# A change to a kernel

A Trainium2 kernel in raw Bass. Each change is traced through the code before it is run; then its result is given, and at the end why.

## The inputs

From the reference program:

~~~python
kernel_name = 'mk_audio_tower_d1_tok_aud1d512_r4_2ed2b3'
~~~

The reference program's inputs, by name, type and shape:

~~~text
x: float32 [64, 5000]
L0_tok_weight: float32 [16, 5000, 128]
L0_tok_bias: float32 [16, 128]
L0_tok_mask: float32 [5000, 128]
L0_attn_W_dq: float32 [128, 64]
L0_attn_W_uq: float32 [64, 128]
L0_attn_W_qr: float32 [64, 16]
L0_attn_W_dkv: float32 [128, 85]
L0_attn_W_ukv: float32 [85, 256]
L0_attn_W_kr: float32 [128, 16]
L0_attn_W_o: float32 [128, 128]
L0_attn_q_ln_g: float32 [64]
L0_attn_q_ln_b: float32 [64]
L0_attn_kv_ln_g: float32 [85]
L0_attn_kv_ln_b: float32 [85]
L0_ffn_gate_w: float32 [64, 128]
L0_ffn_w1: float32 [64, 128, 64]
L0_ffn_w3: float32 [64, 128, 64]
L0_ffn_w2: float32 [64, 64, 128]
L0_ffn_sw1: float32 [128, 128]
L0_ffn_sw3: float32 [128, 128]
L0_ffn_sw2: float32 [128, 128]
~~~

## The kernel

This version passes the check below. Parts that the changes do not touch are left out, as marked.

~~~python
import math
from contextlib import ExitStack
from itertools import islice
import numpy as np
import concourse.bass as bass
from concourse import mybir
ALU = mybir.AluOpType
ACT = mybir.ActivationFunctionType
AX = mybir.AxisListType
F32 = mybir.dt.float32
BF16 = mybir.dt.bfloat16
U32 = mybir.dt.uint32
I32 = mybir.dt.int32
P = 128
B, S, G, D = 64, 16, 5000, 128
NCH = 2 * B * (S // 2) // P
GC = G // P
GREM = G - GC * P
UC = GC // 3
UNITS = 6
RING = 2 * UNITS
NH, DH, R = 8, 16, 2
DK = DH + R
QP, KVP, RD = D // 2, 2 * D // 3, D // 8
E, H = 64, 64
SLOTS, SLOTS2 = 64, 32
NCH1 = 5
DIRECT = NCH - 2
ROWS = (E * SLOTS, E * SLOTS2)
PAIRS = E // 2
PG = 4
GROUPS1, GROUPS = ROWS[0] // (PG * P), sum(ROWS) // (PG * P)
ROUTE_SCALE = 2.5
CAP = 256
GATHERED_EARLY = 4
WREM = 16
LEAD = 3
SCATTERED = {4: (0,), 5: (1,), 6: (2, 3), 7: (4,)}
HELD = 4
POOL_SHARE = (3, 3)
VECTOR_SHARE = (2, 1, 1, 1, 1)
EPS = 1e-5
NEG = -3.0e38
SCALE = 1.0 / math.sqrt(DK)
FAR = 100000.0
C_ID, C_IOTA, C_COS, C_SIN, C_PAR, C_W = 0, 128, 192, 208, 224, 226
C_QKV = 2 * P
M_BEFORE, M_UPTO, M_SAME, M_W = 0, P, 2 * P, 3 * P
def EXPERTS(g):
    slots = SLOTS if g < GROUPS1 else SLOTS2
    count = PG * P // slots
    return (g if g < GROUPS1 else g - GROUPS1) * count, count, slots
def X_BANK(i):
    return (0, 3, 4, 6, 0)[i]
def T_BANK(g):
    return 2 if g < GROUPS1 else (0, 2)[g % 2]
def U_BANK(g):
    return 5 if g == 1 else 1 if g < GROUPS1 else (1, 5)[g % 2]
def M_BANK(g):
# ... lines 60 to 65 stand in the diff
    return (5, 7, 2)[t]
def SPLIT(t):
    return HELD + (2, 2, 4)[t]
def QUARTER(t, n):
# ... lines 70 to 76 stand in the diff
    c[:, C_IOTA:C_IOTA + E] = np.arange(E)
    c[:, C_COS:C_COS + S] = np.cos(np.arange(S))
    c[:, C_SIN:C_SIN + S] = np.sin(np.arange(S))
    c[:, C_PAR:C_PAR + 2] = np.arange(P)[:, None] // SLOTS == np.arange(2)[None]
    return c
def order_masks():
    half, batch = np.arange(P) // B, np.arange(P) % B
    m = np.zeros((P, M_W), np.float32)
    m[:, M_BEFORE:M_BEFORE + P] = batch[:, None] < batch[None, :]
    m[:, M_UPTO:M_UPTO + P] = batch[:, None] <= batch[None, :]
    m[:, M_SAME:M_SAME + P] = batch[:, None] * 2 + half[:, None] < batch[None, :] * 2 + half[None, :]
    return m
def tower_kernel(nc, x, tok_w, tok_b, tok_mask, W_dq, W_uq, W_qr, W_dkv, W_ukv, W_kr, W_o,
                 q_ln_g, q_ln_b, kv_ln_g, kv_ln_b, gate_w, w1, w3, w2, sw1, sw3, sw2, consts, masks, out):
    with ExitStack() as ctx:
        def sb(name, shape, dt=F32):
            return ctx.enter_context(nc.sbuf_tensor(name, shape, dt))
        def sem(name):
# ... lines 95 to 97 left out
        bank = [ctx.enter_context(nc.psum_tensor(f"bank{i}", [P, 512], F32)) for i in range(8)]
        ring = sb("ring", [P, RING * UC * D])
        mask = sb("mask", [P, GC * D])
# ... lines 101 to 116 left out
        half = sb("half", [P, 2])
# ... lines 118 to 121 left out
        xfT = sb("xfT", [P, NCH * P])
# ... lines 123 to 125 left out
        warm = sb("warm", [P, 1])
# ... lines 127 to 141 left out
        wts = sb("wts", [P, NCH, 2])
        msel = sb("msel", [P, NCH, E], BF16)
        flag = sb("flag", [P, 2])
        flag_i = sb("flag_i", [P, 1], I32)
        rank = sb("rank", [P, 2])
        slot = sb("slot", [P, NCH, 2])
        s_idx = sb("scatter_index", [P, NCH, 2], U32)
        g_idx = sb("gather_index", [P, NCH, 2], U32)
        wrem = w2p[0:GREM + 1, 0:S, :]
        def ring_view(a, n):
            return ring[:, a:a + n]
        xs = ring_view(0, sum(ROWS) * D // P).rearrange("p (i d) -> p i d", d=D)
        ys = ring_view(6144, sum(ROWS) * D // P).rearrange("p (i d) -> p i d", d=D)
        yg = ring_view(12288, 2 * NCH * D).rearrange("p (i d) -> p i d", d=D)
        xsT = [ring_view(14336 + 512 * i, 512) for i in range(2)]
        hT = [ring_view(15360 + 512 * i, 512) for i in range(2)]
        sil = [ring_view(16384 + 256 * i, 256).rearrange("p (i h) -> p i h", h=H) for i in range(2)]
        sw13 = ring_view(16896, 2 * D).rearrange("p (a d) -> p a d", a=2)
# ... lines 160 to 166 stand in the diff
        wo, gw, mrem = hres[:, NCH - 1, :], hres[:, NCH - 2, :], hres[:, NCH - 3, :]
        xn = qkn[:, 0:D]
        rjunk = prod[:, 0:2 * E].rearrange("p (k e) -> p k e", k=2)
        m_in = ring_view(0, M_W)
        m_bf = ring_view(512, M_W // 2).bitcast(BF16)
        sel_bf = ring_view(1024, NCH * E // 2).bitcast(BF16).rearrange("p (j e) -> p j e", e=E)
        pick = ring_view(1536, E)
        gates = ring_view(2048, NCH * E).rearrange("p (j e) -> p j e", e=E)
        f_sil = ring_view(3072, 2 * H).rearrange("p (a h) -> p a h", h=H)
        f_mid = ring_view(3328, 2 * H)
        f_midT = ring_view(3584, P)
        def far(j):
            return bank[A_BANK(j)][:, 2 * P:2 * P + 2]
        def raw(j):
            return bank[A_BANK(j)][:, 0:(2 * j + 2) * NH]
        def o_raw(j):
            return bank[A_BANK(j)][:, P:P + D]
        more = [bank[1][:, 0:2 * D], bank[1][:, 2 * D:4 * D], bank[4][:]]
# ... lines 185 to 193 left out
        s_xs = [sem(f"xs_in{i}") for i in range(GROUPS // 2)]
# ... lines 195 to 211 left out
        s_sel, s_rank, s_slot, s_scat = (sem("selected"), sem("ranked"), sem("slots"),
                                                  [sem("scattered_1"), sem("scattered_2")])
        s_top, s_exp, s_gidx = sem("top2"), sem("top2_exp"), sem("gather_slots")
        s_sh1, s_ssil, s_shs, s_sh2, s_shared = (sem("shared_up"), sem("shared_silu"), sem("shared_mid"),
                                                 sem("shared_down"), sem("shared_added"))
        s_t1, s_xsT, s_m1, s_sil, s_hm, s_t2, s_hT, s_m2, s_ys = (
            sem("xs_transposed"), sem("xsT_copied"), sem("up"), sem("silu"), sem("mid"), sem("mid_transposed"),
            sem("midT_copied"), sem("down"), sem("y_copied"))
        s_hmz = sem("mid_zeroed")
# ... lines 221 to 228 left out
        s_dve, s_pool = sem("vector_chain"), sem("gpsimd_chain")
# ... lines 230 to 239 left out
        def _(sp):
            for j in range(NCH):
                for q in range(UNITS):
                    t, par = q // 2, q % 2
                    if j == 0 and par == 0:
                        sp.dma_start(mask[:, t * UC * D:(t + 1) * UC * D],
# ... lines 246 to 277 left out
            load_w2(0, (WREM, H), (0, PAIRS))
            load_w2(0, (0, WREM), (S, PAIRS))
            def load_slots(r, i):
                t = 8 * i - (PG * GROUPS1 if r else 0)
                sp.dma_start(xs[:, 8 * i:8 * i + 8, :],
                             xs_dram[r][P * t:P * (t + 8), :].rearrange("(i p) d -> p i d", p=P)).then_inc(s_xs[i], 16)
            def store_group(g):
                r, t = (0, PG * g) if g < GROUPS1 else (1, PG * (g - GROUPS1))
                sp.wait_ge(s_ys, g + 1)
                sp.dma_start(ys_dram[r][P * t:P * (t + PG), :].rearrange("(i p) d -> p i d", p=P),
                             ys[:, PG * g:PG * g + PG, :]).then_inc(s_yout[r], 16)
            sp.wait_ge(s_tok, 3 * (NCH - 1))
            sp.wait_ge(s_scat[0], 16 * 2 * NCH1)
            for i in range(GROUPS1 // 2):
                load_slots(0, i)
            sp.wait_ge(s_tok, 3 * NCH)
            load_w2(0, (0, WREM), (0, S))
            sp.dma_start(sw13[:, 0, :], sw1).then_inc(s_sw, 16)
            sp.dma_start(sw13[:, 1, :], sw3).then_inc(s_sw, 16)
            sp.dma_start(sw2s, sw2).then_inc(s_sw, 16)
            for g in range(GROUPS1):
                store_group(g)
            sp.wait_ge(s_scat[1], 16 * 2 * (NCH - NCH1))
            for i in range(GROUPS1 // 2, GROUPS // 2):
                load_slots(1, i)
            for g in range(GROUPS1, GROUPS):
                store_group(g)
            def write_out():
                for i in range(NCH // 2):
                    sp.wait_ge(s_fin, 2 * i + 2)
                    for par in range(2):
                        sp.dma_start(out[:, 4 * i + par:4 * i + 4:2, :],
                                     fin[64 * par:64 * par + 64, 2 * i:2 * i + 2, :]).then_inc(s_out, 16)
            write_out()
            sp.wait_ge(s_out, 16 * NCH)
            full = sp.value_load(flag_i[0:1, 0:1], min_val=0, max_val=1)
            with sp.If(full == 1):
                sp.wait_ge(s_yout[0], 16 * GROUPS1)
                sp.dma_start(m_in, masks).then_inc(s_fm, 16)
                sp.wait_ge(s_facc, 1 + NCH * PAIRS)
                for par in range(2):
                    sp.dma_start(out[:, par::2, :], fin[64 * par:64 * par + 64]).then_inc(s_out, 16)
                sp.wait_ge(s_out, 16 * (NCH + 2))
        @block.gpsimd
        def _(pool):
            pool.memset(half[:], -0.5).then_inc(s_pool, 1)
# ... lines 324 to 327 left out
            pool.wait_ge(s_pool, 1)
            def root(s_var, n, a, b, s_rstd):
                pool.wait_ge(s_var, n)
                pool.tensor_tensor(rstd[:, a:b], mv[:, a:b, 1], half[:, 0:b - a], ALU.pow).then_inc(s_rstd, 1)
            pieces = iter([(j, q) for j in range(NCH) for q in range(UNITS)])
            def mask_pieces(n):
                for j, q in islice(pieces, n):
# ... lines 335 to 338 left out
                    pool.tensor_tensor(unit(j, q, SPLIT(q // 2), UC), unit(j, q, SPLIT(q // 2), UC), mask[:, (m + SPLIT(q // 2)) * D:(m + UC) * D],
                                       ALU.mult).then_inc(s_pmask, 1)
# ... lines 341 to 344 left out
            def root_h2(j):
                root(s_var_h2, j + 1, 3, 4, s_rstd_h2)
            def scatter(j):
                if j == 0:
                    pool.wait_ge(s_zero[0], 32)
                if j == NCH1:
                    pool.wait_ge(s_zero[1], 16)
                pool.wait_ge(s_slot, j + 1)
                for k in range(2):
                    pool.indirect_dma_start(
                        out=xs_dram[j // NCH1], out_offset=bass.IndirectOffsetOnAxis(ap=s_idx[:, j, k:k + 1], axis=0),
                        in_=xf[:, j, :], in_offset=None, bounds_check=ROWS[j // NCH1] - 1, oob_is_err=False).then_inc(s_scat[j // NCH1], 16)
            for c in range(NCH):
                b, d = c - 2, c - 3
                mask_pieces(POOL_SHARE[0])
                if d >= 0:
                    root_h2(d)
                if b >= 0:
                    root_qk(b)
                mask_pieces(POOL_SHARE[1])
                if c >= 1:
                    root_h(c - 1)
                for j in SCATTERED.get(c, ()):
                    scatter(j)
            def mid(g):
                pool.wait_ge(s_sil, g + 1)
                if g >= 2:
                    pool.wait_ge(s_t2, g - 1)
                pool.tensor_tensor(hm[g % 2].rearrange("p i (a h) -> p i a h", a=2),
                                   sil[g % 2].rearrange("p i (a h) -> p i a h", a=1).to_broadcast([P, PG, 2, H]),
                                   gt[g % 2].rearrange("p i (a h) -> p i a h", a=2), ALU.mult).then_inc(s_hm, 1)
# ... lines 376 to 383 stand in the diff
            root_h2(NCH - 3)
            mid(0)
            mid(1)
# ... lines 387 to 400 stand in the diff
                    pool.indirect_dma_start(
                        out=yg[:, 2 * j + k, :], out_offset=None, in_=ys_dram[r],
                        in_offset=bass.IndirectOffsetOnAxis(ap=g_idx[:, j, k:k + 1], axis=0),
                        bounds_check=ROWS[r] - 1, oob_is_err=False).then_inc(s_yg[j], 16)
            pool.wait_ge(s_gidx, 2)
            pool.wait_ge(s_yout[0], 16 * GROUPS1)
            for j in range(GATHERED_EARLY):
                gather(j)
            pool.wait_ge(s_ys, GROUPS)
            for j in range(GATHERED_EARLY, NCH1):
                gather(j)
            pool.wait_ge(s_yout[1], 16 * (GROUPS - GROUPS1))
            for j in range(NCH1, NCH):
                gather(j)
        @block.scalar
        def _(act):
            act.dma_start(cst[:], consts).then_inc(s_cst, 16)
            def hold_mask(t):
                act.wait_ge(s_mask[t], 16)
                act.copy(bank[MASK_BANK(t)][:], mask[:, t * UC * D:(t * UC + HELD) * D]).then_inc(s_held, 1)
# ... lines 421 to 430 left out
            for t in range(3):
                last = act.copy(more[t], mask[:, (t * UC + HELD) * D:(t * UC + SPLIT(t)) * D])
            last.then_inc(s_held, 1)
# ... lines 434 to 447 left out
            def norm_xf(j):
                act.wait_ge(s_rstd_h2, j + 1)
                norm(xf[:, j, :], hres[:, j, :], 1).then_inc(s_xf, 1)
# ... lines 451 to 475 left out
            def probs(j):
                n = 2 * j + 2
                act.wait_ge(s_sc, j + 1)
                act.activation(raw(j), sc[:, 0:n * NH], ACT.Exp, scale=SCALE).then_inc(s_p, 1)
            def copy_oT(j):
                act.wait_ge(s_oT, j + 1)
                act.copy(oT[:], bank[A_BANK(j)][:, 0:P]).then_inc(s_oTs, 1)
            def copy_xfT(j):
                act.wait_ge(s_xfT, j + 1)
                act.copy(xfT[:, P * j:P * j + P], bank[A_BANK(j)][:, 256:384]).then_inc(s_xfTs, 1)
            for c in range(NCH):
# ... lines 487 to 502 left out
                if d >= 0:
                    copy_oT(d)
                if b >= 0:
                    copy_xnT(b)
                if d >= 0:
                    norm_xf(d)
                    copy_xfT(d)
                if b >= 0:
                    copy_qkv(b)
                if c == NCH - 1:
                    norm_h(a)
                    copy_xnT(a)
                if b >= 0:
                    probs(b)
                if 0 <= a < NCH - 2:
                    norm_h(a)
            def copy_xsT(g):
                act.wait_ge(s_t1, g + 1)
                if g >= 2:
                    act.wait_ge(s_m1, g - 1)
                act.copy(xsT[g % 2], bank[T_BANK(g)][:]).then_inc(s_xsT, 1)
            def silu(g):
                act.wait_ge(s_m1, g + 1)
# ... lines 526 to 532 stand in the diff
                act.activation(sil[g % 2], both[:, :, 0:H], ACT.Silu).then_inc(s_sil, 1)
            def copy_midT(g):
                act.wait_ge(s_t2, g + 1)
                if g >= 2:
                    act.wait_ge(s_m2, g - 1)
                act.copy(hT[g % 2], bank[M_BANK(g)][:]).then_inc(s_hT, 1)
            def copy_y(g):
                act.wait_ge(s_m2, g + 1)
                act.copy(ys[:, PG * g:PG * g + PG, :], bank[Y_BANK(g)][:].rearrange("p (i d) -> p i d", d=D)).then_inc(s_ys, 1)
            def silu_shared(i):
# ... lines 543 to 549 stand in the diff
            j, k, l = NCH - 3, NCH - 2, NCH - 1
            keep_h(l)
            score_exp(0, NCH1)
            turned_qk(k)
            norm_h(l)
            heads_k(k)
            copy_oT(j)
            heads_v(k)
            copy_xsT(0)
            copy_xnT(l)
            copy_xsT(1)
            probs(k)
            silu(0)
            turned_qk(l)
            norm_xf(j)
            silu(1)
            copy_xsT(2)
            copy_xfT(j)
# ... lines 568 to 611 stand in the diff
                if g + 2 < GROUPS:
                    copy_xsT(g + 2)
                if GROUPS1 < g <= GROUPS:
# ... lines 615 to 620 stand in the diff
            full = act.value_load(flag_i[0:1, 0:1], min_val=0, max_val=1)
            with act.If(full == 1):
                with act.Fori(0, PAIRS) as i:
                    for j in range(NCH):
                        act.wait_ge(s_f1, i * NCH + (j + 1))
                        act.activation(f_sil, bank[0][:, 0:4 * H].rearrange("p (a f) -> p a f", a=2)[:, :, 0:H],
                                       ACT.Silu).then_inc(s_fsil, 1)
                        act.wait_ge(s_ft, i * NCH + (j + 1))
                        act.copy(f_midT, bank[1][:, 0:P]).then_inc(s_fT, 1)
        @block.tensor
        def _(pe):
            pe.wait_ge(s_cst, 16)
            pe.wait_ge(s_x, 16)
            for c in range(GC):
                if c == 32:
                    pe.wait_ge(s_xTs, 1)
                last = pe.transpose(bank[X_BANK(c // 8)][:, (c % 8) * B:(c % 8 + 1) * B], xst[:, c:GC * P:GC], ident[0:B, 0:B])
                if c % 8 == 7:
                    last.then_inc(s_xTp, 1)
            pe.transpose(bank[X_BANK(4)][0:GREM, 448:512], xst[:, GC * P:G], ident[0:B, 0:B]).then_inc(s_xTp, 1)
            pe.wait_ge(s_xTs, 6)
            def sum_genes(j, n):
# ... lines 643 to 647 left out
                elif n % 4 == 2:
# ... lines 649 to 651 left out
                for c in range(a, b):
                    for par in range(2):
                        last = pe.matmul(bank[0][64 * par:64 * par + 64, 0:D], xT[:, (UC * t + c) * B:(UC * t + c + 1) * B],
                                         unit(j, 2 * t + par, c, c + 1), start=(t == 0 and c == 0), stop=False)
                if n == 11:
# ... lines 657 to 659 left out
                    for par in range(2):
                        last = pe.matmul(bank[0][64 * par:64 * par + 64, 0:D], xrem[0:GREM + 1, :],
                                         wrem[:, 2 * j + par, :], start=False, stop=True)
                if n % 4 == 3:
                    last.then_inc(s_tok, 1)
# ... lines 665 to 678 left out
            def qkv(j):
# ... lines 680 to 689 left out
                for par in range(2):
                    for hf in range(2):
                        last = pe.matmul(bank[3][64 * hf:64 * hf + 64, D * par:D * par + D],
                                         ckvT[0:KVP, 64 * par:64 * par + 64], wukv[0:KVP, 0:D], start=True, stop=True)
                last.then_inc(s_qkv, 1)
            def values(j):
                pe.wait_ge(s_kv, 2 * j + 1)
                for par in range(2):
                    for hf in range(2):
                        last = pe.matmul(bank[3][64 * hf:64 * hf + 64, D * par:D * par + D],
                                         ckvT[0:KVP, 64 * par:64 * par + 64], wukv[0:KVP, D:2 * D], start=True, stop=True)
                last.then_inc(s_v, 1)
            def turn_o(j):
                pe.wait_ge(s_o, j + 1)
                if 1 <= j < NCH - 2:
                    pe.wait_ge(s_slot, j)
                pe.transpose(bank[A_BANK(j)][:, 0:P], o[:], ident).then_inc(s_oT, 1)
            def attend(j):
                pe.wait_ge(s_oTs, j + 1)
                pe.matmul(bank[A_BANK(j)][:, P:P + D], oT[:], woT[:], start=True, stop=True).then_inc(s_att, 1)
            def turn_xf(j):
                pe.wait_ge(s_xf, j + 1)
                pe.transpose(bank[A_BANK(j)][:, 256:384], xf[:, j, :], ident).then_inc(s_xfT, 1)
            def gate(j):
                pe.wait_ge(s_xfTs, j + 1)
                pe.matmul(bank[A_BANK(j)][:, 384:384 + E], xfT[:, P * j:P * j + P], gwT[:], start=True, stop=True).then_inc(s_gate, 1)
            def rank_tokens(j):
                pe.wait_ge(s_sel, j + 1)
                pe.wait_ge(s_top, j + 1)
                first = 0 if j < NCH1 else NCH1
                last = pe.matmul(bank[A_BANK(j)][:, 448:448 + E], ltri[:], msel[:, j], start=True, stop=(j == first))
                for i in range(first, j):
                    last = pe.matmul(bank[A_BANK(j)][:, 448:448 + E], ones[:], msel[:, i], start=False, stop=(i == j - 1))
                last.then_inc(s_rank, 1)
            for c in range(NCH):
# ... lines 725 to 735 left out
                if attend_d:
                    turn_o(d)
# ... lines 738 to 740 left out
                if attend_d:
                    attend(d)
# ... lines 743 to 746 left out
                if attend_d:
                    turn_xf(d)
# ... lines 749 to 751 left out
                if attend_d:
                    gate(d)
                if project_b:
                    qkv(b)
                if attend_d:
                    rank_tokens(d)
                sum_genes(c, 5)
                if project_b:
                    values(b)
                for n in range(6, 12):
                    sum_genes(c, n)
                    if c == NCH - 1 and n == 10:
                        turn_xn(c - 1)
                if c == NCH - 1:
                    project(c - 1)
            def turn_xs(g):
                if g % 2 == 0:
                    pe.wait_ge(s_xs[g // 2], 16)
                if g >= 1:
                    pe.wait_ge(s_xsT, g if g <= GROUPS1 else g - 1)
                for i in range(PG):
                    last = pe.transpose(bank[T_BANK(g)][:, i * P:(i + 1) * P], xs[:, PG * g + i, :], ident)
                last.then_inc(s_t1, 1)
            def up(g):
                first, count, slots = EXPERTS(g)
# ... lines 777 to 788 stand in the diff
                                     xsT[g % 2][:, l * slots:(l + 1) * slots],
                                     w13[:, first + l].rearrange("p a h -> p (a h)"), start=True, stop=True)
                last.then_inc(s_m1, 1)
            def turn_mid(g):
                pe.wait_ge(s_hm, g + 1)
                if g >= 1:
                    pe.wait_ge(s_hT, g if g <= GROUPS1 else g - 1)
                if g == GROUPS1:
                    pe.wait_ge(s_kv, 2 * NCH)
                for i in range(PG):
                    last = pe.transpose(bank[M_BANK(g)][:, i * P:(i + 1) * P], hm[MID_TILE(g)][:, i, :], ident)
                last.then_inc(s_t2, 1)
            def down(g):
                first, count, slots = EXPERTS(g)
# ... lines 803 to 810 stand in the diff
                    pe.wait_ge(s_flag, 1)
                for n in range(count // 2):
                    row, tile = 2 * n * slots % P, 2 * n * slots // P
                    last = pe.matmul(bank[Y_BANK(g)][row:row + 2 * slots, tile * D:(tile + 1) * D],
# ... lines 815 to 833 stand in the diff
            qkv(k)
            turn_o(j)
            values(k)
            turn_xs(0)
            attend(j)
            turn_xn(l)
            turn_xs(1)
            project(l)
            up(0)
            up(1)
            turn_qk(l)
            turn_xs(2)
            qkv(l)
            turn_xf(j)
# ... lines 848 to 858 stand in the diff
            rank_tokens(j)
            up(3)
# ... lines 861 to 897 stand in the diff
                if GROUPS1 < g <= GROUPS:
                    turn_mid(g - 1)
                if g >= GROUPS1 + 2:
# ... lines 901 to 907 stand in the diff
                pe.wait_ge(s_ys, GROUPS)
                for j in range(NCH):
                    if j >= 1:
                        pe.wait_ge(s_fgate, j)
                    for i in range(NCH):
                        m = M_UPTO if i < j else M_SAME if i == j else M_BEFORE
                        last = pe.matmul(bank[6][:, 0:E], m_bf[:, m:m + P], sel_bf[:, i, :], start=(i == 0), stop=(i == NCH - 1))
                    last.then_inc(s_fpos, 1)
                with pe.Fori(0, PAIRS) as i:
                    for j in range(NCH):
                        pe.wait_ge(s_facc, i * NCH + (j + 1))
                        pe.matmul(bank[0][:, 0:4 * H], xfT[:, P * j:P * j + P],
                                  w13[:].rearrange("p e a h -> p (e a h)")[:, bass.ds(i * (4 * H), 4 * H)],
                                  start=True, stop=True).then_inc(s_f1, 1)
                        pe.wait_ge(s_fmid, i * NCH + (j + 1))
                        pe.transpose(bank[1][:, 0:P], f_mid, ident).then_inc(s_ft, 1)
                        pe.wait_ge(s_fT, i * NCH + (j + 1))
# ... lines 925 to 927 left out
        def _(dve):
# ... lines 929 to 939 left out
            def turn_rope():
                dve.wait_ge(s_cst, 16)
                dve.wait_ge(s_pw, 64)
                for n, w, wr in ((P, wkr, 0), (QP, wqr, 1)):
# ... lines 944 to 951 left out
                    mark(dve.tensor_tensor(w[0:n, :, 0, :], x1, cos, ALU.mult))
                    mark(dve.tensor_tensor(tmp, x2, sin, ALU.mult))
                    mark(dve.tensor_tensor(w[0:n, :, 1, :], x2, cos, ALU.mult))
                    mark(dve.tensor_tensor(tmp2, x1, sin, ALU.mult))
                    marked()
                    dve.tensor_tensor(w[0:n, :, 0, :], w[0:n, :, 0, :], tmp, ALU.subtract)
                    dve.tensor_tensor(w[0:n, :, 1, :], w[0:n, :, 1, :], tmp2, ALU.add).then_inc(s_rope, 1)
            pieces = iter([(j, t, held) for j in range(NCH) for t in range(3) for held in (1, 0)])
            def mask_pieces(n):
                for j, t, held in islice(pieces, n):
# ... lines 962 to 969 left out
                    elif j == 0:
                        m = mask[:, (t * UC + a) * D:(t * UC + b) * D]
# ... lines 972 to 974 left out
                    dve.tensor_tensor(both(j, t, a, b), both(j, t, a, b),
                                      m.rearrange("p (u f) -> p u f", u=1).to_broadcast([P, 2, (b - a) * D]),
                                      ALU.mult).then_inc(s_masked, 1)
            def aggregate(a, b, s_var):
# ... lines 979 to 981 left out
                if i in (0, 3):
                    dve.tensor_scalar(shift[:, i // 3:i // 3 + 1], mv[:, i, 0:1], -1.0, None, ALU.mult)
                dve.tensor_scalar(mv[:, a:b, 1], mv[:, a:b, 1], EPS, None, ALU.add).then_inc(s_var, 1)
            def norm(out, v, i):
                return dve.tensor_scalar(out, v, mv[:, i, 0:1], rstd[:, i:i + 1], ALU.subtract, ALU.mult)
            def over_keys(q, n):
                return q.rearrange("p (a h) d -> p a h d", a=1).to_broadcast([P, n, NH, q.shape[2]])
            def scores(j):
# ... lines 990 to 996 left out
                mark(dve.tensor_tensor(pr[:, :, :, 0:DH], keys[:, :, :, 0:DH], over_keys(main, n), ALU.mult))
                dve.tensor_tensor(pr[:, :, :, DH:DK], keys[:, :, :, DH:DK], over_keys(turned, n), ALU.mult).then_inc(s_prod, 1)
# ... lines 999 to 1002 left out
                then(dve.tensor_reduce(raw(j).rearrange("p (h s) -> p s h", h=NH),
                                       prod[:, 0:n * f].rearrange("p (s h d) -> p s h d", h=NH, d=DK), AX.X, ALU.add))
# ... lines 1005 to 1012 left out
            def weigh_values(j):
# ... lines 1014 to 1016 left out
                mark(dve.tensor_reduce(mx[:, 1, :], raw(j).rearrange("p (h s) -> p h s", h=NH), AX.X, ALU.add))
                then(dve.tensor_tensor(prod[:, 0:n * D].rearrange("p (h d s) -> p h d s", d=DH, s=n),
                                       vcat[:, :, 0:n].rearrange("p (h d) s -> p h d s", d=DH),
                                       raw(j).rearrange("p (h a s) -> p h a s", h=NH, a=1).to_broadcast([P, NH, DH, n]),
                                       ALU.mult))
                mark(dve.reciprocal(mx[:, 2, :], mx[:, 1, :]))
            def sum_heads(j):
                n = 2 * j + 2
                then(dve.tensor_reduce(o_raw(j), prod[:, 0:n * D].rearrange("p (f s) -> p f s", f=D), AX.X, ALU.add))
                dve.tensor_tensor(o[:].rearrange("p (h d) -> p h d", d=DH), o_raw(j).rearrange("p (h d) -> p h d", d=DH),
                                  mx[:, 2, :].rearrange("p (h a) -> p h a", a=1).to_broadcast([P, NH, DH]), ALU.mult).then_inc(s_o, 1)
# ... lines 1028 to 1044 left out
            def add_attended(j):
                dve.wait_ge(s_att, j + 1)
                then(dve.tensor_tensor(hres[:, j, :], hres[:, j, :], bank[A_BANK(j)][:, P:P + D], ALU.add))
# ... lines 1048 to 1055 left out
            def place(j):
                dve.wait_ge(s_rank, j + 1)
                dve.wait_ge(s_top, j + 1)
                for k in range(2):
                    mark(dve.scalar_tensor_tensor(rjunk[:, k], iota, topi[:, j, k:k + 1], bank[A_BANK(j)][:, 448:448 + E],
                                                  ALU.is_equal, ALU.mult, accum_out=rank[:, k:k + 1]))
                marked()
                slots = float(SLOTS if j < NCH1 else SLOTS2)
                for k in range(2):
                    mark(dve.tensor_scalar(slot[:, j, k:k + 1], topi[:, j, k:k + 1], slots, rank[:, k:k + 1], ALU.mult, ALU.add))
                mark(dve.tensor_scalar(far(j), rank[:], slots, FAR, ALU.is_ge, ALU.mult))
                marked()
                dve.tensor_tensor(s_idx[:, j, :], slot[:, j, :], far(j), ALU.add).then_inc(s_slot, 1)
            def gather_slots(r, first, last):
                dve.tensor_scalar(g_idx[:, first:last], slot[:, first:last], float(ROWS[r] - 1), None, ALU.min).then_inc(s_gidx, 1)
            mask_pieces(LEAD)
            for c in range(NCH):
# ... lines 1073 to 1081 left out
                if c == 0:
                    dve.wait_ge(s_rem, 32)
                    dve.wait_ge(s_mrem, 16)
                    dve.tensor_tensor(wrem[0:GREM], wrem[0:GREM],
                                      mrem[0:GREM, :].rearrange("p (a n) -> p a n", a=1).to_broadcast([GREM, S, D]),
                                      ALU.mult).then_inc(s_remm, 1)
                if b >= 0:
                    norm_qk(b)
                mask_pieces(VECTOR_SHARE[2])
                if d >= 0:
                    choose(d)
                mask_pieces(VECTOR_SHARE[3])
                if d >= 0:
                    place(d)
                if a >= 0:
                    stats_h(a)
                if b >= 0:
                    scores(b)
                mask_pieces(VECTOR_SHARE[4])
                if b >= 0:
                    less_max(b)
                if b >= 0 and c < NCH - 1:
# ... lines 1104 to 1118 stand in the diff
                                             bank[U_BANK(g)][rows].rearrange("p (i f) -> p i f", f=2 * H)[:, :, H:2 * H], ALU.mult)
                last.then_inc(s_hm, 1)
            def weights(first, last):
                n = slice(first, last)
                dve.wait_ge(s_exp, 1 if first == 0 else 2)
                then(dve.tensor_scalar(ew[:, 1, n], ew[:, 0, n], 1.0, None, ALU.add))
                then(dve.reciprocal(ew[:, 2, n], ew[:, 1, n]))
                then(dve.scalar_tensor_tensor(ew[:, 0, n, 0], ew[:, 2, n, 0], 1e-20, ew[:, 2, n, 1], ALU.add, ALU.add))
                then(dve.reciprocal(ew[:, 0, n, 1], ew[:, 0, n, 0]))
                for i in range(2):
                    mark(dve.scalar_tensor_tensor(wts[:, n, i], ew[:, 2, n, i], ROUTE_SCALE, ew[:, 0, n, 1], ALU.mult, ALU.mult))
                marked()
            def combine(j):
                dve.wait_ge(s_yg[j], 32)
                dve.wait_ge(s_shared, j // 4 + 1)
                then(dve.scalar_tensor_tensor(fin[:, j, :], yg[:, 2 * j, :], wts[:, j, 0:1], hres[:, j, :], ALU.mult, ALU.add))
                dve.scalar_tensor_tensor(fin[:, j, :], yg[:, 2 * j + 1, :], wts[:, j, 1:2], fin[:, j, :],
                                         ALU.mult, ALU.add).then_inc(s_fin, 1)
# ... lines 1137 to 1140 left out
            heads(j)
            scores(k)
            less_max(k)
            stats_qk(l)
            add_attended(j)
            norm_qk(l)
            heads(k)
            scores(l)
            less_max(l)
            choose(j)
            add_attended(k)
            heads(l)
            place(j)
            choose(k)
            add_attended(l)
            place(k)
            gather_slots(0, 0, NCH1)
            weights(0, NCH1)
# ... lines 1159 to 1179 stand in the diff
                combine(j)
            full = dve.value_load(flag_i[0:1, 0:1], min_val=0, max_val=1)
            with dve.If(full == 1):
                dve.wait_ge(s_fm, 16)
                mark(dve.tensor_copy(m_bf, m_in))
                for j in range(NCH):
                    then(dve.tensor_scalar(pick, iota, topi[:, j, 0:1], None, ALU.is_equal))
                    dve.scalar_tensor_tensor(sel_bf[:, j, :], iota, topi[:, j, 1:2], pick, ALU.is_equal, ALU.add).then_inc(s_fsel, 1)
                    dve.wait_ge(s_fsel, j + 1)
                for j in range(NCH):
                    if j >= 1:
                        dve.wait_ge(s_fgate, j)
                    then(dve.scalar_tensor_tensor(pick, iota, topi[:, j, 0:1], wts[:, j, 0:1].to_broadcast([P, E]),
                                                  ALU.is_equal, ALU.mult))
                    mark(dve.scalar_tensor_tensor(gates[:, j, :], iota, topi[:, j, 1:2], wts[:, j, 1:2].to_broadcast([P, E]),
                                                  ALU.is_equal, ALU.mult))
                    marked()
                    then(dve.tensor_tensor(pick, pick, gates[:, j, :], ALU.add))
                    dve.wait_ge(s_fpos, j + 1)
                    dve.scalar_tensor_tensor(gates[:, j, :], bank[6][:, 0:E], float(CAP), pick, ALU.is_lt, ALU.mult).then_inc(s_fgate, 1)
# ... lines 1200 to 1202 left out
                with dve.Fori(0, PAIRS) as i:
                    for j in range(NCH):
                        dve.wait_ge(s_fsil, i * NCH + (j + 1))
                        dve.tensor_tensor(f_mid.rearrange("p (a h) -> p a h", h=H), f_sil,
                                          bank[0][:, 0:4 * H].rearrange("p (a f) -> p a f", a=2)[:, :, H:2 * H],
                                          ALU.mult).then_inc(s_fg, 1)
                        dve.wait_ge(s_fg, i * NCH + (j + 1))
                        gj = gates[:, j, bass.ds(i * 2, 2)].rearrange("p (a b) -> p a b", b=1)
                        dve.tensor_tensor(f_mid.rearrange("p (a h) -> p a h", h=H), f_mid.rearrange("p (a h) -> p a h", h=H),
                                          gj.to_broadcast([P, 2, H]), ALU.mult).then_inc(s_fmid, 1)
                        dve.wait_ge(s_f2, i * NCH + (j + 1))
                        dve.tensor_tensor(fin[:, j, :], fin[:, j, :], bank[2][:, 0:D], ALU.add).then_inc(s_facc, 1)
# ... lines 1215 to 1239 left out
~~~

## The check

Each version is built for the chip and then run in the instruction-level simulator with its race detector on. The run must end, and the outputs must be finite and agree with the reference within bounds. A version can fail by a data race, a semaphore race, a deadlock, NaN or inf, wrong values, a read of memory that it has not written, or a refusal by the build. The simulator fills memory that was never written with NaN and refuses most reads of bytes that still belong to an earlier tile.

## Change 1, to the kernel above

~~~diff
--- before.py
+++ after.py
@@ -60,6 +60,8 @@
     return 4 if g < GROUPS1 else (3, 4)[g % 2]
 def Y_BANK(g):
     return 7 if g < GROUPS1 else (7, 6)[g % 2]
+def S_BANK(i):
+    return ((1, 5, 7), (0, 2, 3))[i]
 def A_BANK(j):
     return {NCH - 2: 0, NCH - 1: 5}.get(j, 6)
 def MASK_BANK(t):
@@ -70,7 +72,7 @@
     edges = (0, HELD, SPLIT(t), 10, UC)
     return edges[n], edges[n + 1]
 def MID_TILE(g):
-    return g % 2 + (0 if g < GROUPS1 else 2)
+    return 4 if g == GROUPS1 - 1 else g % 2 + (0 if g < GROUPS1 else 2)
 def shape_constants():
     c = np.zeros((P, C_W), np.float32)
     c[:, C_ID:C_ID + P] = np.eye(P)
@@ -160,7 +162,7 @@
         sw2s = ring_view(17152, D)
         fin = ring_view(17280, NCH * D).rearrange("p (j d) -> p j d", d=D)
         ssil, shs = ring_view(18304, 512), ring_view(18816, 512)
-        hm = [mask[:, 512 * i:512 * i + 512].rearrange("p (i d) -> p i d", d=D) for i in range(4)]
+        hm = [mask[:, a:a + 512].rearrange("p (i d) -> p i d", d=D) for a in (0, 512, 1024, 1536, 4096)]
         gt = [mask[:, 3072 + 512 * i:3584 + 512 * i].rearrange("p (i h) -> p i h", h=2 * H) for i in range(2)]
         xst = w13[0:B].rearrange("p e a h -> p (e a h)")[:, 0:G]
         zeros = w13[:].rearrange("p e a h -> p (e a h)")[:, 6144:8192]
@@ -376,8 +378,8 @@
             pool.wait_ge(s_held, 4)
             pool.wait_ge(s_masked, 6)
             pool.wait_ge(s_pmask, UNITS * NCH)
-            for i in range(2):
-                pool.memset(hm[2 + i], 0.0).then_inc(s_hmz, 1)
+            for i in (4, 2, 3):
+                pool.memset(hm[i], 0.0).then_inc(s_hmz, 1)
             root_qk(NCH - 2)
             root_h(NCH - 1)
             root_qk(NCH - 1)
@@ -387,14 +389,13 @@
             mid(2)
             root_h2(NCH - 2)
             mid(3)
+            scatter(NCH - 3)
+            root_h2(NCH - 1)
             mid(4)
-            root_h2(NCH - 1)
+            scatter(NCH - 2)
             mid(5)
-            scatter(NCH - 3)
+            scatter(NCH - 1)
             mid(6)
-            scatter(NCH - 2)
-            scatter(NCH - 1)
-            mid(7)
             def gather(j):
                 r = j // NCH1
                 for k in range(2):
@@ -526,7 +527,7 @@
                 if g >= 2:
                     act.wait_ge(s_hm, g - 1)
                 both = bank[U_BANK(g)][:].rearrange("p (i f) -> p i f", f=2 * H)
-                if g < GROUPS1:
+                if g < GROUPS1 - 1:
                     for par in range(2):
                         act.activation(gt[g % 2][:, :, H * par:H * par + H], both[:, :, H:2 * H], ACT.Identity,
                                        scale=cst[:, C_PAR + par:C_PAR + par + 1])
@@ -543,7 +544,7 @@
                 act.wait_ge(s_sh1, i + 1)
                 if i == 1:
                     act.wait_ge(s_shs, 1)
-                act.activation(ssil, bank[1][:], ACT.Silu).then_inc(s_ssil, 1)
+                act.activation(ssil, bank[S_BANK(i)[0]][:], ACT.Silu).then_inc(s_ssil, 1)
             def score_exp(first, last):
                 act.wait_ge(s_top, last)
                 act.activation(ew[:, 0, first:last], top[:, first:last, 0:2], ACT.Exp, scale=-1.0).then_inc(s_exp, 1)
@@ -568,44 +569,43 @@
             heads_k(l)
             heads_v(l)
             copy_midT(0)
+            copy_oT(k)
             copy_xsT(3)
             silu(2)
-            copy_oT(k)
+            act.wait_ge(s_pool, 1)
+            act.activation(warm[:], half[:, 0:1], ACT.Exp)
             copy_midT(1)
             copy_y(0)
-            copy_xsT(4)
-            act.wait_ge(s_pool, 1)
-            act.activation(warm[:], half[:, 0:1], ACT.Exp)
             probs(l)
             norm_xf(k)
+            copy_xsT(4)
             silu(3)
             copy_xfT(k)
             copy_y(1)
             copy_midT(2)
             copy_xsT(5)
+            copy_oT(l)
             silu(4)
             copy_y(2)
             copy_midT(3)
+            norm_xf(l)
             copy_xsT(6)
-            copy_oT(l)
             silu(5)
-            norm_xf(l)
+            copy_xfT(l)
+            copy_y(3)
             copy_midT(4)
-            copy_y(3)
-            copy_xfT(l)
             copy_xsT(7)
             silu(6)
+            copy_y(4)
             copy_midT(5)
-            copy_y(4)
             silu(7)
+            copy_y(5)
             copy_midT(6)
-            copy_y(5)
+            copy_xsT(GROUPS1)
+            copy_y(6)
             copy_midT(7)
-            copy_y(6)
+            copy_xsT(GROUPS1 + 1)
             copy_y(7)
-            silu_shared(0)
-            copy_xsT(GROUPS1)
-            copy_xsT(GROUPS1 + 1)
             for g in range(GROUPS1, GROUPS + 2):
                 if g < GROUPS:
                     silu(g)
@@ -615,6 +615,7 @@
                     copy_midT(g - 1)
                 if g >= GROUPS1 + 2:
                     copy_y(g - 2)
+            silu_shared(0)
             silu_shared(1)
             score_exp(NCH1, NCH)
             act.wait_ge(s_flag, 1)
@@ -777,12 +778,12 @@
                 pe.wait_ge(s_xsT, g + 1)
                 if g == 0:
                     pe.wait_ge(s_w13, 32)
-                if g == GROUPS1:
-                    pe.wait_ge(s_shs, 1)
-                if 1 <= g < GROUPS1:
+                if g == GROUPS1 + 1:
+                    pe.wait_ge(s_slot, NCH)
+                if 2 <= g <= GROUPS1:
                     pe.wait_ge(s_sil, g)
-                elif g >= 2:
-                    pe.wait_ge(s_hm, g - 1)
+                if g >= GROUPS1:
+                    pe.wait_ge(s_hm, g - 1 if g > GROUPS1 else g)
                 for l in range(count):
                     row, tile = l * slots % P, l * slots // P
                     last = pe.matmul(bank[U_BANK(g)][row:row + slots, tile * P:(tile + 1) * P],
@@ -803,8 +804,6 @@
                 pe.wait_ge(s_hT, g + 1)
                 if g == 0:
                     pe.wait_ge(s_w2, 16 * 4)
-                if g == GROUPS1:
-                    pe.wait_ge(s_shared, 1)
                 if g >= 1:
                     pe.wait_ge(s_ys, g if g <= GROUPS1 else g - 1)
                 if g == GROUPS1 + 1:
@@ -815,19 +814,18 @@
                                      hT[g % 2][:, 2 * n * slots:2 * (n + 1) * slots], w2p[:, first // 2 + n, :],
                                      start=True, stop=True)
                 last.then_inc(s_m2, 1)
-            def shared(i):
+            def shared_up(i):
                 if i == 0:
                     pe.wait_ge(s_sw, 48)
-                    pe.wait_ge(s_slot, NCH)
-                else:
                     pe.wait_ge(s_hm, GROUPS)
                 for a in range(2):
-                    last = pe.matmul(bank[(1, 5)[a]][:], sw13[:, a, :], xfT[:, 512 * i:512 * i + 512], start=True, stop=True)
+                    last = pe.matmul(bank[S_BANK(i)[a]][:], sw13[:, a, :], xfT[:, 512 * i:512 * i + 512], start=True, stop=True)
                 last.then_inc(s_sh1, 1)
+            def shared_down(i):
                 pe.wait_ge(s_shs, i + 1)
-                pe.wait_ge(s_ys, GROUPS1 if i == 0 else GROUPS - 1)
+                pe.wait_ge(s_ys, GROUPS - 1)
                 for c in range(4):
-                    last = pe.matmul(bank[7][:, c * D:(c + 1) * D], shs[:, c * P:(c + 1) * P], sw2s, start=True, stop=True)
+                    last = pe.matmul(bank[S_BANK(i)[2]][:, c * D:(c + 1) * D], shs[:, c * P:(c + 1) * P], sw2s, start=True, stop=True)
                 last.then_inc(s_sh2, 1)
             j, k, l = NCH - 3, NCH - 2, NCH - 1
             turn_qk(k)
@@ -848,11 +846,11 @@
             turn_mid(0)
             values(l)
             gate(j)
+            turn_o(k)
             up(2)
             turn_xs(3)
-            turn_o(k)
+            attend(k)
             down(0)
-            attend(k)
             turn_mid(1)
             turn_xs(4)
             down(1)
@@ -861,37 +859,36 @@
             turn_mid(2)
             turn_xs(5)
             turn_xf(k)
+            turn_o(l)
             down(2)
             gate(k)
             up(4)
+            attend(l)
             turn_mid(3)
             turn_xs(6)
-            turn_o(l)
             down(3)
-            attend(l)
+            rank_tokens(k)
+            turn_xf(l)
             up(5)
-            rank_tokens(k)
+            gate(l)
             turn_mid(4)
             turn_xs(7)
-            turn_xf(l)
+            down(4)
             up(6)
-            gate(l)
-            down(4)
+            rank_tokens(l)
             turn_mid(5)
-            rank_tokens(l)
             down(5)
             up(7)
             turn_mid(6)
             down(6)
-            turn_mid(7)
-            down(7)
-            shared(0)
             for r, js in enumerate((range(NCH1), range(NCH1, NCH))):
                 for j in js:
                     last = pe.matmul(bank[6][:, E * r:E * r + E], ones[:], msel[:, j], start=(j == js[0]), stop=(j == js[-1]))
             last.then_inc(s_total, 1)
             turn_xs(GROUPS1)
+            turn_mid(7)
             turn_xs(GROUPS1 + 1)
+            down(7)
             for g in range(GROUPS1, GROUPS + 2):
                 if g < GROUPS:
                     up(g)
@@ -901,7 +898,10 @@
                     down(g - 2)
                 if g + 2 < GROUPS:
                     turn_xs(g + 2)
-            shared(1)
+            shared_up(0)
+            shared_up(1)
+            shared_down(0)
+            shared_down(1)
             full = pe.value_load(flag_i[0:1, 0:1], min_val=0, max_val=1)
             with pe.If(full == 1):
                 pe.wait_ge(s_fsel, NCH)
@@ -1104,15 +1104,18 @@
                     heads(b)
             def shared_mid(i):
                 dve.wait_ge(s_ssil, i + 1)
-                dve.tensor_tensor(shs, ssil, bank[5][:], ALU.mult).then_inc(s_shs, 1)
+                if i == 1:
+                    dve.wait_ge(s_sh2, 1)
+                dve.tensor_tensor(shs, ssil, bank[S_BANK(i)[1]][:], ALU.mult).then_inc(s_shs, 1)
             def add_shared(i):
                 dve.wait_ge(s_sh2, i + 1)
                 hv = hres[:, 4 * i:4 * i + 4, :].rearrange("p j d -> p (j d)")
-                dve.tensor_tensor(hv, hv, bank[7][:], ALU.add).then_inc(s_shared, 1)
+                dve.tensor_tensor(hv, hv, bank[S_BANK(i)[2]][:], ALU.add).then_inc(s_shared, 1)
             def mid(g):
                 slots = EXPERTS(g)[2]
                 dve.wait_ge(s_sil, g + 1)
                 dve.wait_ge(s_t2, g - 1)
+                dve.wait_ge(s_hm, g)
                 for r in range(P // slots):
                     rows, half = slice(slots * r, slots * (r + 1)), r % 2 * H
                     last = dve.tensor_tensor(hm[MID_TILE(g)][rows, :, half:half + H], sil[g % 2][rows],
@@ -1159,21 +1162,21 @@
             choose(l)
             place(l)
             gather_slots(1, NCH1, NCH)
-            shared_mid(0)
-            add_shared(0)
+            dve.wait_ge(s_hmz, 3)
+            mid(GROUPS1 - 1)
             dve.wait_ge(s_total, 1)
             for r in range(2):
                 mark(dve.tensor_reduce(flag[:, r:r + 1], bank[6][:, E * r:E * r + E], AX.X, ALU.max))
             marked()
             then(dve.scalar_tensor_tensor(flag[:, 0:1], flag[:, 1:2], float(SLOTS // SLOTS2), flag[:, 0:1], ALU.mult, ALU.max))
             dve.tensor_scalar(flag_i[:], flag[:, 0:1], float(SLOTS), None, ALU.is_gt).then_inc(s_flag, 1)
-            dve.wait_ge(s_hmz, 2)
-            dve.wait_ge(s_hm, GROUPS1)
             for g in range(GROUPS1, GROUPS):
                 mid(g)
+            shared_mid(0)
+            add_shared(0)
+            shared_mid(1)
             for j in range(4):
                 combine(j)
-            shared_mid(1)
             add_shared(1)
             weights(NCH1, NCH)
             for j in range(4, NCH):
~~~

### Trace

1. Hunks in order.
 - New `S_BANK`: (1,5,7) for half 0, (0,2,3) for half 1.
 - `MID_TILE(7)` becomes 4; `hm` gets a fifth tile at `mask[:, 4096:4608]`.
 - Pool: three memsets (4, 2, 3) on `s_hmz`; `mid(7)` dropped; scatters 5, 6, 7 and `root_h2(7)` moved between mids.
 - Scalar: `silu(7)` no longer writes `gt`; `silu_shared` uses `S_BANK`; the order of copies is redone, with `copy_xsT(8)` ahead of `copy_midT(7)` and `silu_shared(0)` after the second-region loop.
 - Tensor: the waits in `up` change; `down(8)` loses `s_shared`; `shared` splits in two; the schedule is redone, with `turn_xs(GROUPS1)` ahead of `turn_mid(7)` and `down(7)`.
 - Vector: `mid(7)` added with `s_hm` waits; shared work moved after `mid(11)`; waits on `s_hmz` 3 and `s_sh2`.
 - The sync engine has no hunk.

2. Constants. NCH = 8, `ROWS` = (4096, 2048), GROUPS1 = 4096/512 = 8, GROUPS = 12. `mask` has 39·128 = 4992 columns, so tile 4 at 4096..4607 fits, and `gt` ends at 4096. Could the memset of tile 4 hit mask data still being read? The pool waits for `s_held` 4, `s_masked` 6 (all six chunk-0 vector pieces, among them the ones that read `mask`) and `s_pmask` 48 before it. Those cover the scalar, vector and pool readers. Closed.

3. `mid(7)` on the vector engine. `slots` = 64, so r runs over 0 and 1: rows 0..63 write columns 0..63 of each tile, rows 64..127 write columns 64..127. That is the block form the parity-scaled `gt` gave. It reads `sil[1]` in SBUF and `bank[1]` in PSUM, one PSUM tensor input, which is legal. The zero half comes from the memset, ordered by `dve.wait_ge(s_hmz, 3)`. Closed.

4. Count of `s_hm`. Pool mids 0..6 bring it to 7. `dve.wait_ge(s_hm, g)` with g = 7 holds until all seven have landed, then the vector engine makes it 8. With g = 8 it waits for its own 8. No two writers overlap, so there is no ambiguity. `silu(9)` waits for `s_hm` 8, so `sil[1]` is not overwritten under `mid(7)`.

5. The waits in `up`.
 - `up(1)` loses `s_sil` 1. It writes bank 5, while `up(0)` and `silu(0)` use bank 1. Bank 5 earlier held mask columns; the tensor-side waits in `sum_genes` are left out, so that older ordering is not visible here.
 - `up(8)` rewrites bank 1 and waits for `s_sil` 8 and `s_hm` 8, which cover `silu(7)` and `mid(7)`.
 - `up(9)` rewrites bank 5, chunk 7's bank, after `s_slot` 8.
 - `up(10)` and `up(11)` wait for `s_hm` 9 and 10.
 These close.

6. Pool scatters. `scatter(5)` before `mid(4)` needs `s_slot` 6, hence `rank_tokens(5)`, issued before `up(3)`. `scatter(6)` before `mid(5)` needs `rank_tokens(6)`, which follows `down(3)` and needs only `mid(3)`. `scatter(7)` before `mid(6)` needs `rank_tokens(7)`, which follows `up(6)` and stands ahead of `turn_mid(5)`; `mid(5)` is not behind that scatter. `root_h2(7)` needs `add_attended(7)`, which follows `attend(7)`, ahead of `turn_mid(3)`. No cycle among these.

7. Totals in bank 6. The matmuls come after `down(6)`, hence after `turn_mid(6)` and `s_hm` 7, hence after the pool's `scatter(7)`, which waited for `s_slot` 8. Every `place` has finished with bank 6. Closed, although the explicit `s_slot` wait moved.

8. Now the boundary between regions. The tensor engine's order is
 `turn_mid(6)`, `down(6)`, totals, `turn_xs(GROUPS1)`, `turn_mid(7)`, `turn_xs(GROUPS1 + 1)`, `down(7)`.
 `turn_xs(8)` has g % 2 == 0, so it executes `pe.wait_ge(s_xs[g // 2], 16)`, that is `s_xs[4]`. Who raises `s_xs[4]`? Only `load_slots(r, i)` with i = 4, through `.then_inc(s_xs[i], 16)`. Its calls are `load_slots(0, i)` for i = 0..3 and `load_slots(1, i)` for i = 4, 5.

9. Where does the sync engine reach `load_slots(1, 4)`? Its printed sequence is
 `for g in range(GROUPS1): store_group(g)`, then `sp.wait_ge(s_scat[1], 16 * 2 * (NCH - NCH1))`, then the region-1 loads.
 Each `store_group(g)` begins with `sp.wait_ge(s_ys, g + 1)`. First trip g = 0 needs `s_ys` 1; middle g = 4 needs 5; last g = 7 needs 8. The loads therefore stand behind `s_ys` 8.

10. Can `s_ys` reach 8 first? It rises once per `copy_y(g)`, so 8 needs `copy_y(7)`, which starts with `act.wait_ge(s_m2, 8)`. `s_m2` rises once per `down(g)`, so 8 needs `down(7)`. That instruction is behind `turn_xs(8)` on the tensor engine. The chain is: `turn_xs(8)` waits for `load_slots(1, 4)`, which waits for `copy_y(7)`, which waits for `down(7)`, which sits behind `turn_xs(8)`. The loop is closed.

11. Is there a way out? A wait on the tensor engine's instruction stream stalls everything after it: the Trainium skill's TensorE page says matmuls start and complete in program order, with only weight loads pulled ahead, and transposes are matmuls. So `down(7)` cannot pass the stalled transpose. The scalar engine is independently caught: `copy_xsT(GROUPS1)` waits for `s_t1` 9 and precedes both `copy_midT(7)` and `copy_y(7)`. Moving only one queue would not free it.

12. Was the old order free of the cycle? There `turn_mid(7)`, `down(7)` and `shared(0)` preceded `turn_xs(GROUPS1)`, and `copy_y(7)` preceded `copy_xsT(GROUPS1)`. So `s_ys` 8 arrived without needing a region-1 load. The removed order carried the guarantee. The hunk offsets from -160/+162 to -376/+378 stay at +2, so no sync line changed in between.

13. Remaining places, briefly. Shared half 1 uses banks 0, 2, 3 after `s_hm` 12, and `shared_down` waits for `s_ys` 11; `shared_mid(1)` waits for `s_sh2` 1 before rewriting `shs`. None of it is reached: the vector engine stops in `mid(8)` on `s_sil` 9, and the pool stops before its late gathers on `s_yout[0]`, which needs `store_group(7)`.

14. Weighing. Steps 8 to 11 give a circular wait on every schedule, independent of data and timing, in fully printed lines. No race visible before that point was found; the only unseen ordering is the old mask use of bank 5 in step 5. The forecast is that the run stops with the tensor engine at `turn_xs(8)`, the sync engine at `store_group(7)` and the scalar engine at `copy_xsT(8)`.

Verdict before the run: it deadlocks (chance of passing: 2 in 100).

### Result

The version deadlocked.

~~~text
DeadlockException: Deadlock detected!
simulate(): machine quiescent with 5 timeline(s) still parked — deadlock:
  Core 0: ACT waits for PE, PE waits for SP, SP waits for ACT.
  The program has branches, so an instruction said to be still to come may never run.
  Core 0: ACT is stuck at I-870 (EventSemaphore, just before kernel.py:524): xs_transposed (Sem189) is 8 and must be >= 9. PE I-2301 (Matmult, kernel.py:774) would add 1, but comes 4 instructions after I-2297, where PE is stuck; 3 more instructions would add to it.
  Core 0: PE is stuck at I-2297 (EventSemaphore, just before kernel.py:774): xs_in4 (Sem129) is 0 and must be >= 16. SP I-191 (DMACopy, kernel.py:284) would add 16, but comes 2 instructions after I-187, where SP is stuck.
  Core 0: SP is stuck at I-187 (DMACopy, kernel.py:289): y_copied (Sem197) is 6 and must be >= 7. ACT I-873 (TensorCopy, kernel.py:542) would add 1, but comes 2 instructions after I-870, where ACT is stuck; 5 more instructions would add to it.
  Core 0: DVE is stuck at I-3339 (EventSemaphore, just before kernel.py:1121): silu (Sem192) is 8 and must be >= 9. ACT I-884 (Activation, kernel.py:534) would add 1, but comes 9 instructions after I-870, where ACT is stuck; 3 more instructions would add to it.
  Core 0: PL is stuck at I-475 (RegisterMove, just before kernel.py:402): y_out_1 (Sem199) is 96 and must be >= 128. SP I-187 (DMACopy, kernel.py:289) would add 16, but SP is stuck at it; 1 more instruction would add to it.
~~~

## Trying a fix

The circular wait of steps 8 to 11 holds: PE at I-2297 needs `xs_in4` 16, SP sits in `store_group(6)` (`y_copied` 6, needs 7), ACT in `copy_xsT(GROUPS1)` (`xs_transposed` 8, needs 9). SP must issue the region-1 loads after `store_group(5)`, whose copy precedes that ACT wait; tensor and scalar orders stay.

~~~diff
--- before.py
+++ after.py
@@ -298,10 +298,10 @@
             sp.dma_start(sw13[:, 1, :], sw3).then_inc(s_sw, 16)
             sp.dma_start(sw2s, sw2).then_inc(s_sw, 16)
-            for g in range(GROUPS1):
+            for g in range(GROUPS1 - 2):
                 store_group(g)
             sp.wait_ge(s_scat[1], 16 * 2 * (NCH - NCH1))
             for i in range(GROUPS1 // 2, GROUPS // 2):
                 load_slots(1, i)
-            for g in range(GROUPS1, GROUPS):
+            for g in range(GROUPS1 - 2, GROUPS):
                 store_group(g)
             def write_out():
~~~

The loads now need only `s_ys` 6 and `s_scat[1]` 96, and `scatter(7)` needs no store. `turn_xs(8)` then frees `copy_xsT(8)`, `copy_y(6)`, `down(7)` and the last stores. The loads fill `xs` columns 4096 to 6143, apart from `ys` and region 0, after `s_tok` 24. All twelve stores remain. The risk is a race in the later, never-executed shared path, where the printed bank waits appear complete. Chance of passing: 88 in 100.

The patched version passed the check.

The pass confirms that placing the region-1 loads between stores 5 and 6 breaks the cycle in the simulator; the patched version was not run on a chip. The patch cures the fault. "SP must issue the region-1 loads after `store_group(5)`" is too strong: ahead of all the stores they would break it too, since `scatter(7)` needs no store. Given up: stores 6 and 7 now stand behind `s_scat[1]` and those loads.

## Why change 1 failed

The rule that decides the case is program order: each queue takes its waits in the order of its code, so a wait also holds back later work that does not need it. The message shows this by placing each needed instruction at or after the one where its queue is stuck.

Before the change, `down(7)` and `copy_y(7)` preceded the second-region transposes and copies, which protected the unchanged SP lines.

The Trainium skill's page on debugging hangs lists unsatisfiable semaphore waits as a cause of hangs, so a chip would hang too (not run).

The trace in hindsight. The forecast of a deadlock was right, and steps 8 to 11 decided it. Step 14 is false in "the sync engine at `store_group(7)`": `copy_y(6)` also follows `copy_xsT(GROUPS1)`, so SP stops in `store_group(6)`. Step 11 is false in "Moving only one queue would not free it": that holds for PE alone or ACT alone, but the patched version reorders only SP's queue and passes. Step 13 holds but is loose in "before its late gathers": the `s_yout[0]` wait for 128 precedes all gathers, with 96 = 6 × 16 reached. Its `s_sil` 9 for the vector engine matches the message. Step 5 left the older ordering of bank 5 open because it rests on left-out lines; the patched version keeps those lines and passed, which settles the doubt for the simulator only.

To carry over. When one region's transposes and copies are moved ahead of the previous region's last results, follow the load they wait for on the DMA-issuing queue, and check that each wait in front of that load is met by work that does not stand behind a moved instruction on any queue, directly or through another wait.
